# A change to a kernel

A Trainium2 kernel in raw Bass. Each change is traced through the code before it is run; then its result is given, and at the end why.

## The inputs

The reference program's inputs, by name, type and shape:

~~~text
L0_attn_hidden_states: float32 [8, 512, 512]
L0_attn_w_q: float32 [512, 512]
L0_attn_w_kv: float32 [64, 512]
L0_attn_w_proj: float32 [512, 512]
L0_attn_b_proj: float32 [512]
L0_ffn_gate_w: float32 [32, 512]
L0_ffn_gate_bias: float32 [32]
L0_ffn_fc1_w: float32 [256, 512]
L0_ffn_fc2_w: float32 [512, 256]
L0_ffn_w1: float32 [32, 256, 256]
L0_ffn_w2: float32 [32, 256, 256]
L0_ffn_shared_up_w: float32 [1024, 512]
L0_ffn_shared_down_w: float32 [512, 1024]
~~~

## The kernel

This version passes the check below. Parts that the changes do not touch are left out, as marked.

~~~python
import numpy as np
import concourse.bass as bass
from concourse import mybir
from contextlib import ExitStack
F32 = mybir.dt.float32
F32R = mybir.dt.float32r
U32 = mybir.dt.uint32
I32 = mybir.dt.int32
ALU = mybir.AluOpType
ACT = mybir.ActivationFunctionType
AX = mybir.AxisListType
P = 128
B, S, D = 8, 512, 512
T = B * S
TB = S // P
G = T // P
KC = D // P
NH, HD = 16, 32
LAT, INTER, E = 256, 256, 32
NG, GE = 4, 8
TOPG, TOPK = 2, 8
# ... lines 22 to 25 left out
FG = LAT + E
# ... lines 27 to 29 left out
ROW = LAT + E + 1
SPARE = P
BIG = 3.0e38
BASE = 16
# ... lines 34 to 40 left out
HALF_SUMS = 2 * T
# ... lines 42 to 45 left out
def three(pe, out, lhs, rhs, first, last):
    (lh, ll), (rh, rl) = lhs, rhs
    pe.matmul(out, ll, rh, start=first, stop=False)
    pe.matmul(out, lh, rl, start=False, stop=False)
    return pe.matmul(out, lh, rh, start=False, stop=last)
def in_a_row(stages, n, per):
    for s in range(n + max(lag for lag, _ in stages)):
        for lag, step in stages:
            if 0 <= s - lag < n:
                step((s - lag) // per, (s - lag) % per)
def pipeline(eng, stages, turns, per):
# ... lines 57 to 62 left out
            for lag, step in stages:
                step(i, s - lag)
    for s in range(max(lag for lag, _ in stages)):
# ... lines 66 to 72 stand in the diff
        def sem(name):
            return ctx.enter_context(nc.semaphore(name))
        R = 2
        ident = cst[:, COL["ident"]]
        wst = spare[:, 0:KC * FG].rearrange("p (c n) -> p c n", c=KC)
        whi = sb("f_whi", [P, KC, FG], F32R)
# ... lines 79 to 86 stand in the diff
        veps = sb("f_veps", [P, TB])
        half = sb("f_half", [P, TB])
        tmp = sb("f_tmp", [P, TB])
        rstd = sb("f_rstd", [P, TB])
        pt = [ctx.enter_context(nc.psum_tensor(f"f_pt{c}", [P, S], F32)) for c in range(KC)]
        pf = [ctx.enter_context(nc.psum_tensor(f"f_pf{i}", [P, S], F32)) for i in range(TB)]
        passed = sem("f_passed")
        w_in, ident_in, cst_in = sem("f_w_in"), sem("f_ident_in"), sem("f_cst_in")
        x_in = [sem(f"f_x_in{u}") for u in range(R)]
# ... lines 96 to 102 stand in the diff
        xl_saved = [sem(f"f_xl_saved{u}") for u in range(R)]
        block = ctx.enter_context(nc.Block())
# ... lines 105 to 111 stand in the diff
            return isinstance(i, int) and i == 0
        @block.sync
        def _(sp):
            for s_ in xnt_saved:
                sp.sem_inc(s_, 16 * BASE)
            def load(i, u):
                if not first(i):
# ... lines 119 to 136 stand in the diff
            act.dma_start(wst[:, :, :], fc1g).then_inc(w_in, 16)
            act.dma_start(ident, consts[:, COL["ident"]]).then_inc(ident_in, 16)
            act.dma_start(cst[:, P:NCONST], consts[:, P:NCONST]).then_inc(cst_in, 16)
            act.wait_ge(w_in, 16)
            nc.scalar.activation(whi[:, :, :], wst[:, :, :], ACT.Copy).then_inc(whi_made, 1)
            def root(i, u):
                act.wait_ge(veps_made, after(i, u, 1, 1))
# ... lines 144 to 154 stand in the diff
                act.wait_ge(lg_made, after(i, u - R, TB, TB))
                for t in range(TB):
                    act.wait_ge(fc_done, after(i, u, TB, t + 1))
                    nc.scalar.activation(xl[u % R][:, t, :], pf[t][:, 0:FG], ACT.Copy).then_inc(xl_made, 1)
                act.wait_ge(xl_made, after(i, u, TB, TB))
                act.dma_start(rows[bass.ds(i * R * S + u * S, S), 0:LAT].rearrange("(i p) l -> p i l", p=P),
                              xl[u % R][:, :, 0:LAT]).then_inc(xl_saved[u % R], 16)
            in_a_row(((0, root), (1, high), (2, latent)), B, R)
            act.wait_ge(cst_in, 16)
        @block.tensor
        def _(pe):
            pe.sem_inc(xnt_done, BASE)
            pe.sem_inc(fc_done, BASE)
# ... lines 168 to 173 stand in the diff
                        mm = pe.transpose(pt[c][:, t * P:(t + 1) * P], xn[:, t, c * P:(c + 1) * P], ident)
                    mm.then_inc(xnt_done, 1)
            def multiply(i, u):
                if first(i) and u == 0:
                    pe.wait_ge(wlo_made, 1)
                pe.wait_ge(lo_made, after(i, u, KC, KC))
                for t in range(TB):
# ... lines 181 to 187 stand in the diff
        @block.vector
        def _(dve):
            for s_ in (veps_made, xn_made, lo_made, lg_made, chain):
                dve.sem_inc(s_, BASE)
            NC = 3 * TB
            def statistics(i, u):
                dve.wait_ge(x_in[u], i * 16 + 16)
                for t in range(TB):
                    nc.vector.bn_stats(stats[:, t, :], xt[u][:, t, :]).then_inc(chain, 1)
                dve.wait_ge(chain, after(i, u, NC, 4))
                dve.wait_ge(xn_made, after(i, u, TB, 0))
# ... lines 199 to 201 left out
                dve.wait_ge(chain, after(i, u, NC, 8))
                nc.vector.tensor_scalar(veps[:, :], mv[:, :, 1], EPS, None, ALU.add).then_inc(veps_made, 1)
            def normalise(i, u):
                dve.wait_ge(half_made, after(i, u, 1, 1))
                dve.wait_ge(veps_made, after(i, u, 1, 1))
                nc.vector.reciprocal(tmp[:, :], half[:, :]).then_inc(chain, 1)
                dve.wait_ge(chain, after(i, u, NC, 9))
                nc.vector.tensor_tensor(tmp[:, :], tmp[:, :], veps[:, :], ALU.mult).then_inc(chain, 1)
                dve.wait_ge(chain, after(i, u, NC, 10))
                nc.vector.scalar_tensor_tensor(out=tmp[:, :], in0=tmp[:, :], scalar=0.25, in1=half[:, :],
                                               op0=ALU.mult, op1=ALU.add).then_inc(chain, 1)
                dve.wait_ge(chain, after(i, u, NC, 11))
                nc.vector.reciprocal(rstd[:, :], tmp[:, :]).then_inc(chain, 1)
                dve.wait_ge(chain, after(i, u, NC, 12))
                for t in range(TB):
                    dve.wait_ge(xnt_done, after(i, u, TB, t + 1 - TB))
                    nc.vector.tensor_scalar(xn[:, t, :], xt[u][:, t, :], mv[:, t, 0:1], rstd[:, t:t + 1],
# ... lines 219 to 229 stand in the diff
                    dve.wait_ge(xl_made, after(i, u, TB, t + 1))
                    nc.vector.tensor_copy(logits[:, bass.ds(i * R * TB + (u * TB + t), 1), :],
                                          xl[u % R][:, t:t + 1, LAT:FG]).then_inc(lg_made, 1)
            dve.wait_ge(whi_made, 1)
            nc.vector.tensor_tensor(wlo[:, :, :], wst[:, :, :], whi[:, :, :].bitcast(F32), ALU.subtract).then_inc(wlo_made, 1)
            in_a_row(((0, statistics), (1, low), (0, normalise), (2, copy_logits)), B, R)
W = 1024
R = 4
class Routing:
    def __init__(self, nc, sb, sem, weights, bias, logits, rows, slots_sb, pads_sb, empty, xs, experts_dram, shifts_dram, cst,
                 ot, sc, pt, res, rot, row, picked_r, ranks, totals):
        self.nc, self.cst, self.bias, self.rows, self.xs = nc, cst, bias, rows, xs
        self.slots_sb, self.pads_sb, self.empty = slots_sb, pads_sb, empty
        self.experts_dram, self.shifts_dram = experts_dram, shifts_dram
        self.ranks, self.totals = ranks, totals
        self.pieces, self.made = [], {}
        for name, dram, hi, lo in weights:
# ... lines 247 to 273 left out
        self.picked = picked_r.bitcast(F32)
        self.ones_r, self.tri_r = sb("r_ones_r", [P, P], F32R), sb("r_tri", [P, P], F32R)
# ... lines 276 to 294 stand in the diff
    def save_tables(self, sp):
        sp.wait_ge(self.named, 1)
        sp.wait_ge(self.weighed, 1)
        sp.dma_start(self.rows[:, LAT:ROW].rearrange("(g p) r -> p g r", p=P), self.tagged).then_inc(self.tagged_saved, 16)
# ... lines 299 to 305 left out
    def low_parts(self, pool):
        nc, empty = self.nc, self.empty
        nc.gpsimd.memset(empty[:, :], 0.0).then_inc(self.empty_made, 1)
        pool.wait_ge(self.empty_made, 1)
        nc.gpsimd.tensor_copy(empty[:, ROW - 1:ROW].bitcast(U32), self.cst[:, COL["spare"]]).then_inc(self.empty_made, 1)
        pool.wait_ge(self.empty_made, 2)
        pool.dma_start(self.xs[FULL_TILES * P:SLOTS, :].rearrange("(a p) r -> p a r", p=P),
                       empty[:, :].unsqueeze(1).broadcast_to([P, E, ROW])).then_inc(self.tail_sent, 16)
        nc.gpsimd.tensor_copy(self.tagged[:, :, E:E + 1].bitcast(U32), self.cst[:, COL["token"]].unsqueeze(2)).then_inc(self.named, 1)
        for k, (dram, hi, lo, n) in enumerate(self.pieces):
            pool.wait_ge(self.hi_made, k + 1)
            for a in range(0, n, S):
                part = slice(a, a + S)
                last = nc.gpsimd.tensor_tensor(lo[:, part], self.stage[k % R][:, part], hi[:, part].bitcast(F32), ALU.subtract)
            last.then_inc(self.lo_made, 1)
# ... lines 321 to 326 left out
    def high_parts(self, act, first, end):
        for k in range(first, end):
            dram, hi, lo, n = self.pieces[k]
# ... lines 330 to 347 left out
    def choose(self, dve):
# ... lines 349 to 361 left out
        first, second = biased.rearrange("p g (n e) -> p (g n) e", e=GE), None
        large, small = self.large, self.small
        while n:
            to = [a[:, 0:G * NG * n].rearrange("p (m e) -> p m e", e=n) for a in (large, small)]
# ... lines 366 to 375 left out
            first, second = to
# ... lines 377 to 385 left out
        earlier = (self.cst[:, COL["earlier"]].rearrange("p (a b) -> p a b", a=NG).unsqueeze(1)
                   .broadcast_to([P, G, NG, NG]))
# ... lines 388 to 405 left out
    def place(self, dve):
# ... lines 407 to 429 left out
        for h in range(2):
            gs = slice(h * G // 2, (h + 1) * G // 2)
            last = nc.vector.tensor_tensor(inc[:, gs, :], inc[:, gs, :],
# ... lines 433 to 459 left out
    def tables(self, dve):
        nc, link, cst = self.nc, lambda ins: self.link(dve, ins), self.cst
        expert_f, due_f = self.expert_f, self.due_f
        link(nc.vector.tensor_tensor(self.owner, self.end.unsqueeze(1).broadcast_to([P, 6, E]),
                                     cst[:, COL["tile"]].unsqueeze(2).broadcast_to([P, 6, E]), ALU.is_le))
# ... lines 465 to 467 left out
        link(nc.vector.tensor_tensor(due_f, expert_f[:, 0:3], expert_f[:, 3:6], ALU.subtract))
        link(nc.vector.tensor_scalar(due_f, due_f, 2.0, 16.0 * E, ALU.is_ge, ALU.mult))
        link(nc.vector.tensor_tensor(due_f, due_f, cst[:, COL["due"]], ALU.add))
# ... lines 471 to 476 left out
PACE = B * NH * TB // (G // 2)
HC = NH // KC
SHALF = S // 2
# ... lines 480 to 485 stand in the diff
Q_AT = {q_slot(n): n for n in range(1, KC)}
U_ORDER = []
# ... lines 488 to 491 left out
U_ORDER += ["q0", "kv", "vt"]
QK_AT = {"q1": 0, "q2": 1, "q3": 2, "q0": 3, "kv": 4}
# ... lines 494 to 500 stand in the diff
            return ctx.enter_context(nc.sbuf_tensor(name, shape, dt))
        def sem(name):
            return sems.enter_context(nc.semaphore(name))
        def pb(name):
            return ctx.enter_context(nc.psum_tensor(name, [P, S], F32))
        ident = cst[:, COL["ident"]]
        mask = cst[:, COL["mask"]]
        tables = {"q": (cst[:, COL["cosq"]], cst[:, COL["sinq"]]), "k": (cst[:, COL["cosk"]], cst[:, COL["sink"]])}
        (wq_hi, wq_lo), (wkv_hi, wkv_lo), (up_hi, up_lo), (down_hi, down_lo) = [
            [w.rearrange("p (c n) -> p c n", c=c) for w in pair]
            for pair, c in ((wq, KC), (wkv, KC), (wup, KC), (wdown, SC))]
        kv = sb("m_kv", [P, S])
        q = sb("m_q", [P, S])
        rot = sb("m_rot", [P, S])
        qhi = sb("m_qhi", [P, S], F32R)
# ... lines 516 to 523 left out
        pt = sb("m_pt", [P, HC, NSP])
# ... lines 525 to 527 left out
        sq_parts = sb("m_sq_parts", [P, 2, 2, SHALF], F32R)
# ... lines 529 to 539 left out
        qk_copied, hi_made = sem("m_qk_copied"), sem("m_hi_made")
        exp_done, relu_made, sqhi_made = sem("m_exp_done"), sem("m_relu_made"), sem("m_sqhi_made")
        ta_out, tb_out, o_out = sem("m_ta_out"), sem("m_tb_out"), sem("m_o_out")
# ... lines 543 to 549 stand in the diff
        sent = [sem(f"m_sent{u}") for u in range(2)]
        zeroed = sem("m_zeroed")
        pads_sent = sem("m_pads_sent")
        proj_in = sem("m_proj_in")
        routing = Routing(nc, sb, sem, weights, bias, logits, rows, slots_sb, pads_sb, empty, xs, experts_dram, shifts_dram, cst,
                          ot_flat[:, :], sc[:, :, :].rearrange("p a n -> p (a n)"), pt[:, :, :].rearrange("p a n -> p (a n)"),
# ... lines 556 to 560 left out
        def stacked(b, c):
            return b * (2 * NQ) + (16 * BASE + NQ * (c // 2 + c % 2))
        def before(b, c):
            return (b, c - 1) if c else (b - 1, KC - 1)
# ... lines 565 to 573 stand in the diff
                sp.wait_ge(s_done, at(b, NH * TB, HC * TB * (c - 1)))
                def move(j, k, src):
                    sp.dma_start(qs[k * HD:(k + 1) * HD, c % 2, j, :].bitcast(F32),
                                 src[j * HD:(j + 1) * HD, :].bitcast(F32)).then_inc(qs_in[c % 2][j], 16)
                for j in range(HC):
                    move(j, 0, qhi)
                    move(j, 1, qhi)
                    if j == 0:
                        sp.wait_ge(lo_made, at(turn, NQK, QK_AT[f"q{c}"] + 1))
                    move(j, 2, qlo)
# ... lines 584 to 590 stand in the diff
            routing.save_tables(sp)
            sp.sem_inc(tables_saved, 1)
            def turn(b, last):
                stack(b, 1, b)
                sp.wait_ge(saved, b * 32 + 16 * BASE)
                sp.dma_start(res[:, :, :], x[bass.ds(b * S, S), :].rearrange("(i p) d -> p i d", p=P)
                             ).then_inc(res_in, 16)
# ... lines 598 to 605 left out
                    stack(b + 1, 0, b)
            with sp.Fori(0, B - 1) as b:
# ... lines 608 to 614 stand in the diff
            for a in sums:
                pool.dma_start(a[T:T + SPARE, :], empty[:, 0:LAT]).then_inc(zeroed, 16)
            pool.wait_ge(routing.slots_made, 1)
            pool.wait_ge(routing.pads_made, 1)
            pool.wait_ge(routing.tagged_saved, 16)
            pool.wait_ge(routing.tail_sent, 16)
            def load(g):
                pool.dma_start(row[g % 2][:, :], rows[g * P:(g + 1) * P, :]).then_inc(row_in[g % 2], 16)
            def scatter(g, k):
                pool.wait_ge(exp_done, at(g // 2, PACE, 2 * (g % 2 * TOPK + k)))
                pool.sem_inc(pool_passed, 1)
                pool.indirect_dma_start(out=xs, out_offset=bass.IndirectOffsetOnAxis(ap=slots_sb[:, g, k:k + 1], axis=0),
                                        in_=row[g % 2][:, :], in_offset=None).then_inc(sent[g % 2], 16)
            def fill(g):
                pool.indirect_dma_start(out=xs, out_offset=bass.IndirectOffsetOnAxis(ap=pads_sb[:, g:g + 1], axis=0),
# ... lines 630 to 632 left out
            for g in range(G):
                if g % 2 == 0:
                    for a in sums:
                        pool.dma_start(a[g * P:(g + 2) * P, :].rearrange("(g p) l -> p g l", p=P),
                                       empty[:, 0:LAT].unsqueeze(1).broadcast_to([P, 2, LAT])).then_inc(zeroed, 16)
# ... lines 638 to 649 left out
            pool.wait_ge(zeroed, 16 * len(sums) * (1 + G // 2))
            pool.sem_inc(all_sent, 1)
        def act_program(act, load_first_rows):
            for s_ in (exp_done, relu_made, sqhi_made, ta_out, tb_out, o_out):
                act.sem_inc(s_, BASE)
            act.sem_inc(qk_copied, BASE - 2)
            act.sem_inc(hi_made, BASE - 2)
            act.sem_inc(saved, 16 * BASE)
            def copy_out(b, name):
                act.wait_ge(u_done, at(b, NU, U_AT[name] + 1))
                if name == "kv":
                    act.wait_ge(v_made, at(b, 1, 0))
                    act.wait_ge(lo_made, at(b, NQK, QK_AT["kv"] + 1 - NQK))
                else:
                    act.wait_ge(lo_made, at(b, NQK, QK_AT[name] if name in ("q2", "q3") else 0 if name == "q1" else QK_AT["q3"] + 1))
                nc.scalar.activation((kv if name == "kv" else q)[:, :], psU[:, :], ACT.Copy).then_inc(qk_copied, 1)
            def high(b, name):
                act.wait_ge(rotated, at(b, NQK, QK_AT[name] + 1))
                if name == "kv":
                    act.wait_ge(s_done, at(b, NH * TB, NH * TB))
                    nc.scalar.activation(ks[:, :], kv[0:96, :], ACT.Copy).then_inc(hi_made, 1)
                else:
                    c = int(name[1:])
                    bb, cc = before(b if c else b + 1, c)
# ... lines 674 to 679 stand in the diff
            for name in ("q0", "kv"):
                copy_out(-1, name)
            routing.copy_totals(act)
            for name in ("q0", "kv"):
                high(-1, name)
            routing.high_parts(act, n, len(routing.pieces))
            def batch(b, first):
                def exps(h, i):
                    k = h * TB + ROWS.index(i)
# ... lines 689 to 694 left out
                def tb(h):
                    act.wait_ge(t_done, at(b, 3 * NH, 3 * h + 2))
                    nc.scalar.activation(pt[:, h % HC, 512:1024], psT[1][:, :], ACT.Copy).then_inc(tb_out, 1)
                def ta(h, c):
                    act.wait_ge(t_done, at(b, 3 * NH, 3 * h + (1 if c == 0 else 3)))
                    if c == 0:
                        act.wait_ge(pv_done, at(b, KC, h // HC))
                        nc.scalar.activation(pt[:, h % HC, 0:512], psT[0][:, :], ACT.Copy).then_inc(ta_out, 1)
                    else:
                        nc.scalar.activation(pt[:, h % HC, 1024:1280], psT[0][:, 0:256], ACT.Copy).then_inc(ta_out, 1)
# ... lines 705 to 708 left out
                def shared(s):
# ... lines 710 to 712 left out
                    nc.scalar.activation(relu[:, :], psU[:, 0:SHALF], ACT.Relu).then_inc(relu_made, 1)
# ... lines 714 to 716 left out
                for s in range(NSLOT):
# ... lines 718 to 721 left out
                    if s == 2 and not first:
                        store(b - 1, 1, at(b, 8, 0))
                    if s == 1 and first:
                        act.wait_ge(routing.lo_made, len(routing.pieces))
# ... lines 726 to 732 left out
                        high(b, f"q{Q_AT[s - 2]}")
                    if 0 <= t < NH:
                        tb(t)
# ... lines 736 to 741 stand in the diff
                    high(b, "q0")
                    high(b, "kv")
# ... lines 744 to 747 left out
            def store(b, half, added):
                act.wait_ge(y_out, added)
                act.dma_start(partial[bass.ds(b * S + half * SHALF, SHALF), :].rearrange("(i p) d -> p i d", p=P),
                              res[:, 2 * half:2 * half + 2, :]).then_inc(saved, 16)
            for b in range(B):
                batch(b, b == 0)
            store(B - 1, 1, at(B, 8, 0))
        def dve_program(dve):
            dve.sem_inc(rot_step, BASE - 2 * 3)
            dve.sem_inc(rotated, BASE - 2)
            dve.sem_inc(lo_made, BASE - 2)
            dve.sem_inc(v_made, BASE - 1)
            for s_ in (s_out, inv_made, scaled, sq_made, sqlo_made, res_made, y_out):
                dve.sem_inc(s_, BASE)
# ... lines 762 to 777 left out
            def low_part(b, name):
                dve.wait_ge(hi_made, at(b, NQK, QK_AT[name] + 1))
                dve.wait_ge(rotated, at(b, NQK, QK_AT[name] + 1))
                if name == "kv":
                    nc.vector.tensor_tensor(ks[HD:2 * HD, :], kv[HD:2 * HD, :], ks[HD:2 * HD, :].bitcast(F32),
                                            ALU.subtract).then_inc(lo_made, 1)
                else:
                    c = int(name[1:])
                    bb, cc = before(b if c else b + 1, c)
                    for j in range(HC):
                        dve.wait_ge(qs_in[cc % 2][j], stacked(bb, cc))
                    nc.vector.tensor_tensor(qlo[:, :], q[:, :], qhi[:, :].bitcast(F32), ALU.subtract).then_inc(lo_made, 1)
            def place_values(b):
                dve.wait_ge(u_done, at(b, NU, U_AT["vt"] + 1))
                dve.wait_ge(pv_done, at(b, KC, KC))
# ... lines 793 to 798 stand in the diff
            for name in ("q0", "kv"):
                low_part(-1, name)
            place_values(-1)
            routing.place(dve)
            def batch(b, first):
                def mask_and_min(h, i):
                    k = h * TB + ROWS.index(i)
# ... lines 806 to 823 left out
                def shared(s):
# ... lines 825 to 828 left out
                    dve.wait_ge(sqhi_made, at(b, NH, s + 1))
                    dve.wait_ge(y_step, at(b, NH, s - 1))
# ... lines 831 to 836 stand in the diff
                    if 1 <= s <= NH:
                        shared(s - 1)
# ... lines 839 to 843 left out
                    if s in (0, 1) and not first:
# ... lines 845 to 887 left out
            add_result(B, -2)
            add_result(B, -1)
        def pe_program(pe):
            for s_ in (s_done, t_done, pv_done, y_step, y_done):
                pe.sem_inc(s_, BASE)
            pe.sem_inc(u_done, BASE - 3)
# ... lines 894 to 900 left out
                else:
                    pe.wait_ge(qk_copied, at(b, NQK, QK_AT[last] + 1))
# ... lines 903 to 910 stand in the diff
                mm.then_inc(u_done, 1)
            def queries(b, n):
                cols = slice(n * P, (n + 1) * P)
                project(b, f"q{n}", wq_hi[:, :, cols], wq_lo[:, :, cols])
            def turn_values(b):
                bank_free(b, "vt")
                pe.wait_ge(rotated, at(b, NQK, QK_AT["kv"] + 1))
# ... lines 918 to 924 stand in the diff
            routing.rank(pe)
            turn_values(-1)
            def batch(b, first):
                def up(s):
                    tok = slice(s // 8 * SHALF, (s // 8 + 1) * SHALF)
                    cols = slice(s % 8 * P, (s % 8 + 1) * P)
                    bank_free(b, f"up{s}")
                    if first and s == 0:
                        pe.wait_ge(routing.lo_made, routing.made["wup"])
                    for c in range(KC):
                        mm = three(pe, psU[:, 0:SHALF], (up_hi[:, c, cols], up_lo[:, c, cols]),
                                   (xh[:, c, tok], xlo[:, c, tok]), c == 0, c == KC - 1)
                    mm.then_inc(u_done, 1)
                def down(s):
                    if first and s == 0:
                        pe.wait_ge(routing.lo_made, routing.made["wdown"])
# ... lines 941 to 944 left out
                    for i in range(2):
                        tok = slice(i * P, (i + 1) * P)
                        mm = three(pe, psY[i][:, :], (sqhi[:, s % 2, tok], sqlo[:, s % 2, tok]),
                                   (down_hi[:, s % 8, :], down_lo[:, s % 8, :]), s % 8 == 0, s % 8 == 7)
                    mm.then_inc(y_step, 1)
# ... lines 950 to 961 left out
                def transposes(h, g):
# ... lines 963 to 972 left out
                    for bank, j, i in todo:
                        first, query = PTC[j]
                        to = (first + i * P - query) % 512
                        mm = pe.transpose(psT[bank][:, to:to + P], sc[:, h % 2, SPC[i] + j * P:SPC[i] + (j + 1) * P], ident)
                    mm.then_inc(t_done, 1)
                def values(c, key_tiles):
                    last = HC * c + HC - 1
                    for j in key_tiles:
# ... lines 981 to 989 left out
                        first, query = PTC[j]
                        for n in range(HC):
                            mm = pe.matmul(psO[n * HD:(n + 1) * HD, query:S], vals[:, j, :], pt[:, n, first:first + S - query],
# ... lines 993 to 1028 left out
            def attention_result(b, n):
                pe.wait_ge(y_out, at(b, 8, n // 4 * 8 + n % 4 + 3))
                tok = slice(n % 4 * P, (n % 4 + 1) * P)
                for c in range(KC):
                    mm = pe.matmul(psY[n % 2][:, :], ot[:, c, tok], wproj[:, c, :], start=(c == 0), stop=(c == KC - 1))
# ... lines 1034 to 1043 left out
NR = 16
NY = 2 * FLIGHT
PER = SLOT_TILES
NP, RC = 8, 5
FIRST_ROWS = 6
def experts(nc, sems, ends, w1, w2, fc2, cst, experts_dram, shifts_dram, xs, both_sums, sums, partial, out):
    with ExitStack() as ctx:
        def sb(name, shape, dt=F32):
            return ctx.enter_context(nc.sbuf_tensor(name, shape, dt))
        def sem(name):
            return sems.enter_context(nc.semaphore(name))
        def pb(name):
            return ctx.enter_context(nc.psum_tensor(name, [P, S], F32))
# ... lines 1057 to 1067 left out
        fc2_hi, fc2_lo = (sb(f"e_fc2_{n}", [P, LC, D], F32R) for n in ("hi", "lo"))
# ... lines 1069 to 1087 left out
        total_made, turned, yhi_made, ylo_made = sem("e_total_made"), sem("e_turned"), sem("e_yhi_made"), sem("e_ylo_made")
        done, finished, saved = sem("e_done"), sem("e_finished"), sem("e_saved")
        def after(eng, *names):
            for name in names:
                eng.wait_ge(*ends[name])
        def num(i, u, n=0):
            return i * PER + (BASE + u + n)
        def landed(eng, i, u):
            eng.wait_ge(added[u % FLIGHT], i * (16 * PER // FLIGHT) + 16 * (u // FLIGHT + 1))
        def first(i, u, n):
            return isinstance(i, int) and i * PER + u < n
# ... lines 1099 to 1106 left out
        def sp_program(sp):
            after(sp, "q_done")
            def load(k):
# ... lines 1110 to 1137 left out
            for g in range(0, G, 2):
                rows, r = slice(g * P, (g + 2) * P), g // 2 % RC
# ... lines 1140 to 1149 left out
        def act_program(act):
            for s_ in (xt_made, ht_made):
                act.sem_inc(s_, BASE)
            def load(i, u):
# ... lines 1154 to 1251 left out
        def pe_program(pe):
# ... lines 1253 to 1256 left out
            def turn_x(i, u):
                pe.wait_ge(row_in[u % NR], i * (16 * PER // NR) + 16 * (u // NR + 1))
                for c in range(LC):
                    mm = pe.transpose(psX[u % 2][:, c * P:(c + 1) * P], row[u % NR][:, c * P:(c + 1) * P], ident)
# ... lines 1261 to 1264 left out
            def product(i, u, w, out, lhs, done):
                e = expert[u % PER]
                for c in range(LC):
                    mm = pe.matmul(out[u % 2][:, 0:INTER], lhs[u % 2][:, c * P:(c + 1) * P],
# ... lines 1269 to 1274 left out
            def turn_h(i, u):
                pe.wait_ge(relu_made, num(i, u, 1))
                for c in range(IC):
                    mm = pe.transpose(psT[u % 2][:, c * P:(c + 1) * P], relu[u % 2][:, c * P:(c + 1) * P], ident)
# ... lines 1279 to 1286 left out
            def turn(g):
# ... lines 1288 to 1292 left out
                for c in range(LC):
                    mm = pe.transpose(psX[g % 2][:, c * P:(c + 1) * P], total[g % 2][:, c * P:(c + 1) * P], ident)
                mm.then_inc(turned, 1)
            def multiply(g):
# ... lines 1297 to 1303 left out
                for c in range(LC):
                    tok = slice(c * P, (c + 1) * P)
                    mm = three(pe, psY[g % 2][:, :], (yhi[g % 2][:, tok], ylo[g % 2][:, tok]),
# ... lines 1307 to 1314 left out
def constant_table():
# ... lines 1316 to 1326 left out
    xs = (base[None] ** ((t - S // 2) / f(128))[:, None]).astype(f)
    d = p % HD
    cos, sin, xs = (np.asarray(a[:, d % (HD // 2)].T, np.float64) for a in (np.cos(freqs.astype(np.float64)), np.sin(freqs.astype(np.float64)), xs))
    sign = np.where(d < HD // 2, -1.0, 1.0)[:, None]
    w = float(f(HD ** -0.5))
    c[:, COL["cosq"]], c[:, COL["sinq"]] = -w * cos * xs, -w * sign * sin * xs
    c[:, COL["cosk"]], c[:, COL["sink"]] = w * cos / xs, w * sign * sin / xs
# ... lines 1334 to 1337 left out
    c[:, COL["due"]] = 16 * E * np.maximum((tile - 2) // FLIGHT, 0)
    c[:, COL["lane"]] = p[:, None]
# ... lines 1340 to 1347 stand in the diff
    shifts_dram = nc.dram_tensor("tile_shifts", (3 * P,), F32, kind="Internal").ap()
    both_sums = nc.dram_tensor("sums", (2 * HALF_SUMS, LAT), F32, kind="Internal").ap()
    sums = [both_sums[u * HALF_SUMS:(u + 1) * HALF_SUMS, :] for u in range(2)]
    partial = nc.dram_tensor("partial", (T, D), F32, kind="Internal").ap()
# ... lines 1352 to 1357 stand in the diff
            halves = {n: tuple(sb(f"{n}_{h}", [P, w.shape[1]], F32R) for h in ("hi", "lo"))
                      for n, w in (("wq", wq), ("wkv", wkv), ("wup", wup), ("wdown", wdown))}
            halves = {n: tuple(a[:, :] for a in pair) for n, pair in halves.items()}
            slots_sb = sb("slots", [P, G, TOPK], U32)
            pads_sb = sb("pads", [P, E], U32)
            empty = sb("empty", [P, ROW])
            proj = sb("proj", [P, KC, D])
# ... lines 1365 to 1373 stand in the diff
        block = ctx.enter_context(nc.Block())
        @block.sync
        def _(sp):
            attention[0](sp)
            late[0](sp)
        @block.gpsimd
        def _(pool):
            attention[1](pool)
            late[1](pool)
        @block.scalar
        def _(act):
            attention[2](act, late[-1])
# ... lines 1386 to 1428 left out
~~~

## The check

Each version is built for the chip and then run in the instruction-level simulator with its race detector on. The run must end, and the outputs must be finite and agree with the reference within bounds. A version can fail by a data race, a semaphore race, a deadlock, NaN or inf, wrong values, a read of memory that it has not written, or a refusal by the build. The simulator fills memory that was never written with NaN and refuses most reads of bytes that still belong to an earlier tile. The race detector takes semaphore waits and drains, with what follows from them, as order. Queue order serves between TensorE's matmuls and transposes, except in the row-tile case below; on another engine it does not order a compute instruction's write after an earlier compute instruction's read, whatever the distance. It also counts as data races, when nothing orders them, two engines on one PSUM bank and 32-partition quadrant, reads included; two matmuls from different row tiles of one tiling mode into one bank and quadrant; and two Pool instructions in which different Q7 cores both read or both write the same 16 partitions, the cores being counted from each operand's start partition. A wait on an engine's compute instruction covers its earlier compute instructions. Most reads of SBUF or PSUM bytes last written under another tensor's name are refused, padding included.

## Change 1, to the kernel above

~~~diff
--- before.py
+++ after.py
@@ -66,7 +66,7 @@
         for lag, step in stages:
             if s < lag:
                 step(turns, s - lag)
-def front(nc, x, consts, fc1g, xnt_hi, xnt_lo, rows, cst, logits, spare):
+def front(nc, x, consts, fc1g, xnt, rows, cst, logits, spare, turned, kept):
     with ExitStack() as ctx:
         def sb(name, shape, dt=F32):
             return ctx.enter_context(nc.sbuf_tensor(name, shape, dt))
@@ -79,8 +79,10 @@
         wlo = sb("f_wlo", [P, KC, FG], F32R)
         xt = [sb(f"f_xt{u}", [P, TB, D]) for u in range(R)]
         xn = sb("f_xn", [P, TB, D])
+        xf = [a[:, :, :] for a in turned]
         hi = [sb(f"f_hi{u}", [P, KC, S], F32R) for u in range(R)]
         lo = [sb(f"f_lo{u}", [P, KC, S], F32R) for u in range(R)]
+        parts = [kept if u == 0 else (hi[u % R], lo[u % R]) for u in range(B)]
         xl = [sb(f"f_xl{u}", [P, TB, FG]) for u in range(R)]
         stats = sb("f_stats", [P, TB, 6])
         mv = sb("f_mv", [P, TB, 2])
@@ -96,7 +98,7 @@
         chain = sem("f_dve_chain")
         whi_made, wlo_made = sem("f_whi_made"), sem("f_wlo_made")
         veps_made, half_made = sem("f_veps_made"), sem("f_half_made")
-        xn_made, xnt_done = sem("f_xn_made"), sem("f_xnt_done")
+        xn_made, xnt_done, xf_made = sem("f_xn_made"), sem("f_xnt_done"), sem("f_xf_made")
         hi_made, lo_made = sem("f_hi_made"), sem("f_lo_made")
         fc_done, xl_made, lg_made = sem("f_fc_done"), sem("f_xl_made"), sem("f_lg_made")
         xnt_saved = [sem(f"f_xnt_saved{u}") for u in range(R)]
@@ -105,7 +107,7 @@
         def after(i, u, per, n):
             return i * (R * per) + (u * per + BASE + n)
         def stored(i, u):
-            return i * 32 + (16 * BASE + 32 * (u // R + 1))
+            return i * 16 + (16 * BASE + 16 * (u // R + 1))
         def xl_stored(i, u):
             return i * 16 + (16 * BASE + 16 * (u // R + 1))
         def first(i):
@@ -119,18 +121,16 @@
                     sp.wait_ge(xn_made, after(i, u - R, TB, TB))
                 sp.dma_start(xt[u][:, :, :], x[bass.ds(i * R * S + u * S, S), :].rearrange("(i p) d -> p i d", p=P)
                              ).then_inc(x_in[u], 16)
-            def store_halves(i, u):
-                sp.wait_ge(lo_made, after(i, u, KC, KC))
-                for half_of, to in ((hi, xnt_hi), (lo, xnt_lo)):
-                    sp.dma_start(to[bass.ds(i * R + u, 1)].rearrange("a p c s -> (a p) c s"),
-                                 half_of[u % R][:, :, :].bitcast(F32)).then_inc(xnt_saved[u % R], 16)
-            in_a_row(((0, load), (2, store_halves)), B, R)
+            def store_turned(i, u):
+                sp.wait_ge(xf_made, after(i, u, KC, KC))
+                sp.dma_start(xnt[bass.ds(i * R + u, 1)].rearrange("a p c s -> (a p) c s"), xf[u % R]).then_inc(xnt_saved[u % R], 16)
+            in_a_row(((0, load), (2, store_turned)), B, R)
             for u in range(R):
                 sp.wait_ge(xnt_saved[u], stored(B // R - 1, u))
                 sp.wait_ge(xl_saved[u], xl_stored(B // R - 1, u))
         @block.scalar
         def _(act):
-            for s_ in (hi_made, half_made, xl_made):
+            for s_ in (hi_made, half_made, xl_made, xf_made):
                 act.sem_inc(s_, BASE)
             for s_ in xl_saved:
                 act.sem_inc(s_, 16 * BASE)
@@ -144,11 +144,13 @@
                 nc.scalar.activation(half[:, :], veps[:, :], ACT.Sqrt, scale=0.25).then_inc(half_made, 1)
             def high(i, u):
                 act.wait_ge(xnt_done, after(i, u, TB, TB))
+                act.wait_ge(fc_done, after(i, u - R, TB, TB))
+                for c in range(KC):
+                    nc.scalar.activation(parts[u][0][:, c, :], pt[c][:, :], ACT.Copy).then_inc(hi_made, 1)
                 if not first(i):
                     act.wait_ge(xnt_saved[u % R], stored(i, u - R))
-                act.wait_ge(fc_done, after(i, u - R, TB, TB))
                 for c in range(KC):
-                    nc.scalar.activation(hi[u % R][:, c, :], pt[c][:, :], ACT.Copy).then_inc(hi_made, 1)
+                    nc.scalar.activation(xf[u % R][:, c, :], pt[c][:, :], ACT.Copy).then_inc(xf_made, 1)
             def latent(i, u):
                 if not first(i):
                     act.wait_ge(xl_saved[u % R], xl_stored(i, u - R))
@@ -168,6 +170,7 @@
             pe.wait_ge(ident_in, 16)
             def turn(i, u):
                 pe.wait_ge(lo_made, after(i, u, KC, 0))
+                pe.wait_ge(xf_made, after(i, u, KC, 0))
                 for t in range(TB):
                     pe.wait_ge(xn_made, after(i, u, TB, t + 1))
                     for c in range(KC):
@@ -181,7 +184,7 @@
                     pe.wait_ge(xl_made, after(i, u - 1, TB, t + 1))
                     for c in range(KC):
                         tok = slice(t * P, (t + 1) * P)
-                        mm = three(pe, pf[t][:, 0:FG], (hi[u % R][:, c, tok], lo[u % R][:, c, tok]),
+                        mm = three(pe, pf[t][:, 0:FG], (parts[u][0][:, c, tok], parts[u][1][:, c, tok]),
                                    (whi[:, c, :], wlo[:, c, :]), c == 0, c == KC - 1)
                     mm.then_inc(fc_done, 1)
             in_a_row(((1, turn), (2, multiply)), B, R)
@@ -219,11 +222,9 @@
                                             ALU.subtract, ALU.mult).then_inc(xn_made, 1)
             def low(i, u):
                 dve.wait_ge(fc_done, after(i, u - R, TB, TB))
-                if not first(i):
-                    dve.wait_ge(xnt_saved[u % R], stored(i, u - R))
                 for c in range(KC):
                     dve.wait_ge(hi_made, after(i, u, KC, c + 1))
-                    nc.vector.tensor_tensor(lo[u % R][:, c, :], pt[c][:, :], hi[u % R][:, c, :].bitcast(F32),
+                    nc.vector.tensor_tensor(parts[u][1][:, c, :], pt[c][:, :], parts[u][0][:, c, :].bitcast(F32),
                                             ALU.subtract).then_inc(lo_made, 1)
             def copy_logits(i, u):
                 for t in range(TB):
@@ -276,19 +277,16 @@
         self.landed = [sem(f"r_landed{r}") for r in range(R)]
         self.hi_made, self.lo_made = sem("r_hi_made"), sem("r_lo_made")
         self.chain, self.b_in, self.exp_made, self.picked_made = sem("r_dve_chain"), sem("r_b_in"), sem("r_exp_made"), sem("r_picked_made")
-        self.counted, self.ones_made, self.rounded, self.x_in = sem("r_counted"), sem("r_ones_made"), sem("r_rounded"), sem("r_x_in")
+        self.counted, self.ones_made, self.rounded = sem("r_counted"), sem("r_ones_made"), sem("r_rounded")
         self.totals_copied = sem("r_totals_copied")
         self.empty_made, self.tail_sent = sem("r_empty_made"), sem("r_tail_sent")
         self.weighed, self.tagged_saved, self.named = sem("r_weighed"), sem("r_tagged_saved"), sem("r_named")
         self.slots_made, self.pads_made = sem("r_slots_made"), sem("r_pads_made")
         self.expert_made, self.expert_saved = sem("r_expert_made"), sem("r_expert_saved")
         self.linked = 0
-    def load_inputs(self, sp, halves):
+    def load_inputs(self, sp):
         sp.dma_start(self.bia, self.bias.partition_broadcast(P)).then_inc(self.b_in, 16)
         for k, (dram, hi, lo, n) in enumerate(self.pieces):
-            if k == self.made["wq"]:
-                for to, src in halves:
-                    sp.dma_start(to[:, :, :].bitcast(F32), src[0]).then_inc(self.x_in, 16)
             if k >= R:
                 sp.wait_ge(self.lo_made, k - R + 1)
             sp.dma_start(self.stage[k % R][:, 0:n], dram).then_inc(self.landed[k % R], 16)
@@ -480,6 +478,7 @@
 ROWS = [3, 2, 1, 0]
 SPC = [0, 128, 384, 768]
 NSP = 10 * P
+TOKENS_AT = [11, 17]
 PTC = {0: (0, 0), 1: (512, 128), 3: (896, 384), 2: (1024, 256)}
 def q_slot(n):
     return (n - 1) * HC
@@ -494,7 +493,7 @@
 NQK = len(QK_AT)
 NU = len(U_ORDER)
 U_AT = {n: k for k, n in enumerate(U_ORDER)}
-def middle(nc, sems, x, bproj, xnt_hi, xnt_lo, xh, xlo, rows, wq, wkv, wproj, wup, wdown, cst, slots_sb, pads_sb, empty, xs, sums, partial,
+def middle(nc, sems, x, bproj, xnt, xh, xlo, rows, wq, wkv, wproj, wup, wdown, cst, slots_sb, pads_sb, empty, xs, sums, partial,
            logits, ot_flat, bias, experts_dram, shifts_dram, wproj_dram, weights):
     with ExitStack() as ctx:
         def sb(name, shape, dt=F32):
@@ -543,7 +542,8 @@
         rot_step, rotated, lo_made, v_made = sem("m_rot_step"), sem("m_rotated"), sem("m_lo_made"), sem("m_v_made")
         s_out, inv_made, scaled = sem("m_s_out"), sem("m_inv_made"), sem("m_scaled")
         sq_made, sqlo_made, res_made, y_out = sem("m_sq_made"), sem("m_sqlo_made"), sem("m_res_made"), sem("m_y_out")
-        xh_in, xlo_in, bp_in, res_in = sem("m_xh_in"), sem("m_xlo_in"), sem("m_bp_in"), sem("m_res_in")
+        x_in = [sem(f"m_x_in{h}") for h in range(2)]
+        xh_made, xlo_made, bp_in, res_in = sem("m_xh_made"), sem("m_xlo_made"), sem("m_bp_in"), sem("m_res_in")
         qs_in = [[sem(f"m_qs_in{u}_{j}") for j in range(HC)] for u in range(2)]
         saved = sem("m_saved")
         row_in = [sem(f"m_row_in{u}") for u in range(2)]
@@ -565,9 +565,8 @@
         def sp_program(sp):
             def load_tokens(b, h):
                 tok = slice(h * SHALF, (h + 1) * SHALF)
-                for to, src, landed in ((xh, xnt_hi, xh_in), (xlo, xnt_lo, xlo_in)):
-                    sp.dma_start(to[:, :, tok].bitcast(F32),
-                                 src[bass.ds(b, 1)].rearrange("a p c s -> (a p) c s")[:, :, tok]).then_inc(landed, 16)
+                sp.dma_start(xlo[:, :, tok].bitcast(F32),
+                             xnt[bass.ds(b, 1)].rearrange("a p c s -> (a p) c s")[:, :, tok]).then_inc(x_in[h], 16)
             def stack(b, c, turn):
                 sp.wait_ge(hi_made, at(turn, NQK, QK_AT[f"q{c}"] + 1))
                 sp.sem_inc(sp_passed, 1)
@@ -584,7 +583,7 @@
             for j in range(HC):
                 sp.sem_inc(qs_in[0][j], 16 * BASE - NQ)
                 sp.sem_inc(qs_in[1][j], 16 * BASE)
-            routing.load_inputs(sp, ((xh, xnt_hi), (xlo, xnt_lo)))
+            routing.load_inputs(sp)
             stack(0, 0, -1)
             sp.dma_start(wproj[:, :, :].rearrange("p c n -> p (c n)"), wproj_dram).then_inc(proj_in, 16)
             sp.dma_start(bp[:, :], bproj.partition_broadcast(P)).then_inc(bp_in, 16)
@@ -608,7 +607,7 @@
                 turn(b, False)
             turn(B - 1, True)
             for landed, value in (*((a, stacked(B - 1, 2 + u)) for u in range(2) for a in qs_in[u]),
-                                  (xh_in, 32 * (B - 1)), (xlo_in, 32 * (B - 1))):
+                                  *((a, 16 * (B - 1)) for a in x_in)):
                 sp.wait_ge(landed, value)
         def pool_program(pool):
             routing.low_parts(pool)
@@ -674,6 +673,10 @@
                     for j in range(HC):
                         act.wait_ge(qs_in[cc % 2][j], stacked(bb, cc))
                     nc.scalar.activation(qhi[:, :], q[:, :], ACT.Copy).then_inc(hi_made, 1)
+            def high_tokens(b, h):
+                tok = slice(h * SHALF, (h + 1) * SHALF)
+                act.wait_ge(x_in[h], b * 16)
+                nc.scalar.activation(xh[:, :, tok], xlo[:, :, tok].bitcast(F32), ACT.Copy).then_inc(xh_made, 1)
             n = routing.made["wup"]
             routing.exponentials(act)
             routing.high_parts(act, 0, n)
@@ -736,6 +739,8 @@
                         ta(t, 2)
                     if s in Q_AT:
                         copy_out(b, f"q{Q_AT[s]}")
+                    if b < B - 1 and s in TOKENS_AT:
+                        high_tokens(b + 1, TOKENS_AT.index(s))
                 if b < B - 1:
                     copy_out(b, "q0")
                     copy_out(b, "kv")
@@ -793,6 +798,11 @@
                 nc.vector.tensor_copy(vals[:, :, :],
                                       psU[:, :].rearrange("p (t n) -> p t n", n=P)[:, :, 3 * HD:4 * HD]
                                       ).then_inc(v_made, 1)
+            def low_tokens(b, h):
+                tok = slice(h * SHALF, (h + 1) * SHALF)
+                dve.wait_ge(xh_made, 2 * b + h - 1)
+                nc.vector.tensor_tensor(xlo[:, :, tok], xlo[:, :, tok].bitcast(F32), xh[:, :, tok].bitcast(F32),
+                                        ALU.subtract).then_inc(xlo_made, 1)
             routing.choose(dve)
             for name in ("q0", "kv"):
                 rotate(-1, name)
@@ -831,6 +841,10 @@
                     nc.vector.tensor_tensor(sqlo[:, s % 2, :], sq[:, :], sqhi[:, s % 2, :].bitcast(F32),
                                             ALU.subtract).then_inc(sqlo_made, 1)
                 for s in range(NSLOT):
+                    if b < B - 1 and s - 1 == TOKENS_AT[0]:
+                        low_tokens(b + 1, 0)
+                    if b < B - 1 and s == TOKENS_AT[1]:
+                        low_tokens(b + 1, 1)
                     if s < NH:
                         mask_and_min(s, ROWS[0])
                         mask_and_min(s, ROWS[1])
@@ -903,8 +917,7 @@
             def project(b, name, whi, wlo):
                 bank_free(b, name)
                 if name == "q0" and b >= 0:
-                    pe.wait_ge(xh_in, b * 32 + 32)
-                    pe.wait_ge(xlo_in, b * 32 + 32)
+                    pe.wait_ge(xlo_made, 2 * b + 2)
                 for c in range(KC):
                     mm = three(pe, psU[:, :], (whi[:, c, :], wlo[:, c, :]), (xh[:, c, :], xlo[:, c, :]),
                                c == 0, c == KC - 1)
@@ -918,7 +931,6 @@
                 for i in range(TB):
                     mm = pe.transpose(psU[:, i * P:(i + 1) * P], kv[:, i * P:(i + 1) * P], ident)
                 mm.then_inc(u_done, 1)
-            pe.wait_ge(routing.x_in, 32)
             pe.wait_ge(routing.lo_made, routing.made["wq"])
             queries(-1, 0)
             project(-1, "kv", wkv_hi, wkv_lo)
@@ -1340,8 +1352,7 @@
     c[:, COL["spare"]] = 4 * HALF_SUMS + p[:, None]
     return c
 def build(nc, x, w_fc1_gate, gate_bias, wq, wkv, wproj, bproj, wup, wdown, w1, w2, wfc2, consts, out):
-    xnt_hi = nc.dram_tensor("xnt_hi", (B, P, KC, S), F32, kind="Internal").ap()
-    xnt_lo = nc.dram_tensor("xnt_lo", (B, P, KC, S), F32, kind="Internal").ap()
+    xnt = nc.dram_tensor("xnt", (B, P, KC, S), F32, kind="Internal").ap()
     rows = nc.dram_tensor("rows", (T, ROW), F32, kind="Internal").ap()
     slot_rows = nc.dram_tensor("slot_rows", (SLOTS, ROW), F32, kind="Internal").ap()
     experts_dram = nc.dram_tensor("tile_experts", (NTABLE,), I32, kind="Internal").ap()
@@ -1352,6 +1363,8 @@
     with ExitStack() as ctx:
         cst = ctx.enter_context(nc.sbuf_tensor("cst", [P, NCONST], F32))
         sems = ctx.enter_context(ExitStack())
+        with ExitStack() as before:
+            turned = [before.enter_context(nc.sbuf_tensor(f"turned{u}", [P, KC, S], F32)) for u in range(2)]
         with ExitStack() as inner:
             def sb(name, shape, dt=F32):
                 return inner.enter_context(nc.sbuf_tensor(name, shape, dt))
@@ -1365,9 +1378,9 @@
             xh, xlo = (sb(n, [P, KC, S], F32R) for n in ("xh", "xlo"))
             ot = sb("ot", [P, KC * S])
             logits = ot[:, 0:G * E].rearrange("p (g e) -> p g e", e=E)
-            front(nc, x, consts, w_fc1_gate, xnt_hi, xnt_lo, rows, cst, logits,
-                  proj[:, :, :].rearrange("p c n -> p (c n)"))
-            attention = middle(nc, sems, x, bproj, xnt_hi, xnt_lo, xh, xlo, rows, halves["wq"], halves["wkv"], proj, halves["wup"], halves["wdown"],
+            front(nc, x, consts, w_fc1_gate, xnt, rows, cst, logits,
+                  proj[:, :, :].rearrange("p c n -> p (c n)"), turned, (xh, xlo))
+            attention = middle(nc, sems, x, bproj, xnt, xh, xlo, rows, halves["wq"], halves["wkv"], proj, halves["wup"], halves["wdown"],
                    cst, slots_sb, pads_sb, empty, slot_rows, sums, partial, logits, ot, gate_bias, experts_dram, shifts_dram, wproj,
                    [(n, w, *halves[n]) for n, w in (("wkv", wkv), ("wq", wq), ("wup", wup), ("wdown", wdown))])
         late = experts(nc, sems, attention[-1], w1, w2, wfc2, cst, experts_dram, shifts_dram, slot_rows, both_sums, sums, partial, out)
~~~

### Trace

1. Hunks in order.
- `front`: takes `xnt`, `turned`, `kept`.
- Buffers: `xf` is the two `turned` tensors, `parts` a list of B pairs.
- New semaphore `xf_made`; `stored` drops from 32 to 16 per store.
- `store_turned`: one DMA of `xf[u % R]`, replacing two.
- ACT: BASE for `xf_made`; `high` writes `parts[u][0]` and then `xf` from `pt[c]`.
- PE: `turn` waits on `xf_made`; `multiply` reads `parts`.
- DVE: `low` writes `parts[u][1]` and loses its `xnt_saved` wait.
- `Routing`: no `x_in`, no load of `xh`/`xlo`.
- `TOKENS_AT = [11, 17]`; `middle` takes `xnt`.
- `middle`: `x_in[h]`, `xh_made`, `xlo_made`; `load_tokens` fills only `xlo`; `high_tokens` on ACT, `low_tokens` on DVE; PE waits on `xlo_made`.
- `build`: one DRAM `xnt`; `turned` allocated in a closed `before` stack.

2. Does `turned` collide with something live in the front? It is 2 x 4 x 512 x 4 = 16384 bytes per partition, released before `inner` opens. The first tensors of `inner` are `halves`, beginning with `wq` hi and lo. By `queries`, `wq` has four columns blocks of 128 for each of four chunks, so 8192 bytes each, 16384 together. The released range is thus the `wq` halves, which `high_parts` and `low_parts` write only in `middle`. `wst` lies in `proj`, which is later. Use of a handle after its stack has closed also occurs for `attention[0](sp)`, run after `inner` closes. SP waits for `xnt_saved[u]` at `stored(3, u)` before its front program ends, so the DMA reads are finished there.

3. Store counts. `in_a_row(..., B, R)` calls `step((s - lag) // per, (s - lag) % per)`; with n = 8 and per = 2, i is 0..3 and u is 0..1. Each `xnt_saved[u]` starts at 256 and receives 16 per i. `stored(3, u)` = 48 + 256 + 16 = 320 = 256 + 4 x 16. `high` at i = 1 waits for `stored(1, u - 2)` = 16 + 256 + 0 = 272, the store of i = 0. The reuse of `xf[u]` is ordered.

4. `xf_made` counts. It starts at 16 and gains 4 per batch. `turn(0, 0)` waits for 16, `turn(0, 1)` for 20, `turn(3, 1)` for 24 + 4 + 16 = 44, which is 7 batches x 4 + 16. `store_turned(0, 0)` waits for 20, all four copies. So PE does not rewrite `pt` before ACT has taken both copies and, through `lo_made`, DVE has read it. PE against the readers is closed.

5. Are the two readers of `pt[c]` ordered against each other? Each `pt[c]` is [P, 512] fp32, 2 KiB, one whole bank on all four quadrants. In the first batch ACT runs `nc.scalar.activation(parts[u][0][:, c, :], pt[c][:, :], ACT.Copy).then_inc(hi_made, 1)` for c = 0..3, then at once `nc.scalar.activation(xf[u % R][:, c, :], pt[c][:, :], ACT.Copy).then_inc(xf_made, 1)` for c = 0..3. The only wait between is on `xnt_saved`, skipped for i = 0; later it names a DMA of an earlier batch.

6. DVE in `low(0, 0)` waits on `fc_done` at after(0, -2, 4, 4) = -8 + 16 + 4 = 12, already met by the 16, and on `hi_made` at 17, 18, 19, 20; then it reads `pt[c][:, :]`. `hi_made` orders ACT's first copy of bank c before the DVE read. Nothing on ACT waits for `lo_made` before the second copy, and nothing on DVE waits for `xf_made`. For c = 3, DVE is released at 20, as ACT goes on to `xf`; for every c the ACT `xf` read and the DVE subtraction read one bank and all its quadrants with no path between them. The Trainium skill, on PSUM, counts a ScalarE read with a VectorE read of one bank and quadrant as a collision, and the check includes reads. The old code had only one ACT read per bank, closed by `hi_made`.

7. Could timing hide it? ACT does c = 0..3 twice and DVE follows roughly one bank behind the first pass, so actual overlap in the same bank may be small. The detector takes waits as order, though, not distance, so the pair stays unordered in every batch.

8. What does `parts` hold? `parts[u]` is indexed with u in {0, 1}, although the list has B entries. `parts[0]` is `kept`, so batches 0, 2, 4 and 6 all write `xh` and `xlo`. The overwrite is ordered by `fc_done` at after(i, u - R, TB, TB), so it is no race. At the end `xh`/`xlo` hold batch 6.

9. Who needs them? `queries(-1, 0)` and `project(-1, "kv", ...)` in `middle` read `xh` and `xlo` as batch 0, as does `up` in batch 0. The removed code loaded `src[0]`; nothing printed reloads it. Batch 0 would therefore be computed from batch 6's tokens: finite and wrong. That is a second certain fault, seen only when outputs are compared.

10. Middle counts. `x_in[h]` gains 16 per load of batches 1..7; `high_tokens(b + 1, h)` waits for 16(b + 1), and the end waits for 112 = 16 x 7. `xh_made` runs 1, 2, 3, ...; `low_tokens(1, 0)` waits for 1, `low_tokens(1, 1)` for 2. `project(0, "q0")` waits for 2, both halves. Last, b + 1 = 7: `low_tokens(7, 1)` waits for 14. All agree.

11. Reuse of `xlo` and `xh` halves in `middle`: the DMA's release stands in SP lines left out, so whether PE's reads are finished cannot be settled here. If they gate the DMA, ACT's wait on `x_in[h]` passes that order on to `xh`, and `xh_made` to DVE. `NSLOT` is left out too, so that slot 17 exists is not shown.

12. Weighing. Steps 5 and 6 give an unordered ACT and DVE read of the same PSUM bank in the first front batch, on any schedule. Step 8 gives wrong values at the end, which are met later. The forecast is a data race by PSUM bank conflict on `pt[c]`, with wrong values as the failure if the detector somehow let that pass.

Verdict before the run: it fails with a data race (chance of passing: 3 in 100).

### Result

The version failed with a data race.

~~~text
PsumBankConflict: PSUM bank conflict (core 0): DVE READ(f_pt0) and the earlier Activation READ(f_pt0) both use PSUM bank 0, partitions 0-31, and nothing orders them: the earlier instruction is Activation instruction #11 and engine DVE is only synchronized with Activation instructions through #7.
Prior Instruction I-111 : ACT Activation out=[dt.float32@turned0_set:[[2048, 128], [1, 512]]] in=[dt.float32@f_pt0_set:[[512, 128], [1, 512]], 0, 1, 0] func=ActivationFunctionType.Copy  update:S[f_xf_made]++1
Current Instruction I-961 : DVE TensorTensor wait:S[f_hi_made]>=17 out=[dt.float32r@xlo_set:[[2048, 128], [1, 512]]] in=[dt.float32@f_pt0_set:[[512, 128], [1, 512]], dt.float32@xh_set:[[2048, 128], [1, 512]]] op=AluOpType.subtract  update:S[f_lo_made]++1
~~~

## Trying a fix

Step 6 found it: Activation #11 is the `xf` copy of `f_pt0`, and DVE, released by `f_hi_made` >= 17, knows Activation only through #7. ACT must wait for `lo_made` before its second reads. The patch also mends step 8's `parts[u]`, whose batch index is `i * R + u`.

~~~diff
--- before.py
+++ after.py
@@ -147,7 +147,8 @@
                 act.wait_ge(fc_done, after(i, u - R, TB, TB))
                 for c in range(KC):
-                    nc.scalar.activation(parts[u][0][:, c, :], pt[c][:, :], ACT.Copy).then_inc(hi_made, 1)
+                    nc.scalar.activation(parts[i * R + u][0][:, c, :], pt[c][:, :], ACT.Copy).then_inc(hi_made, 1)
                 if not first(i):
                     act.wait_ge(xnt_saved[u % R], stored(i, u - R))
+                act.wait_ge(lo_made, after(i, u, KC, KC))
                 for c in range(KC):
                     nc.scalar.activation(xf[u % R][:, c, :], pt[c][:, :], ACT.Copy).then_inc(xf_made, 1)
@@ -185,5 +186,5 @@
                     for c in range(KC):
                         tok = slice(t * P, (t + 1) * P)
-                        mm = three(pe, pf[t][:, 0:FG], (parts[u][0][:, c, tok], parts[u][1][:, c, tok]),
+                        mm = three(pe, pf[t][:, 0:FG], (parts[i * R + u][0][:, c, tok], parts[i * R + u][1][:, c, tok]),
                                    (whi[:, c, :], wlo[:, c, :]), c == 0, c == KC - 1)
                     mm.then_inc(fc_done, 1)
@@ -225,5 +226,5 @@
                 for c in range(KC):
                     dve.wait_ge(hi_made, after(i, u, KC, c + 1))
-                    nc.vector.tensor_tensor(parts[u][1][:, c, :], pt[c][:, :], parts[u][0][:, c, :].bitcast(F32),
+                    nc.vector.tensor_tensor(parts[i * R + u][1][:, c, :], pt[c][:, :], parts[i * R + u][0][:, c, :].bitcast(F32),
                                             ALU.subtract).then_inc(lo_made, 1)
             def copy_logits(i, u):
~~~

Every DVE read of `pt` now ends before ACT reads it for `xf`. The DVE subtraction needs only `hi_made` and older `fc_done` counts, so the wait closes no cycle. `kept` then receives batch 0 alone, and batches 1 to 7 alternate between the `hi` and `lo` pairs. The remaining risk lies in `middle`, where left-out SP lines gate the reuse of `xlo`, and slot 17 rests on a left-out `NSLOT`. A pass is likely. Chance of passing: 82 in 100.

The patched version passed the check.

The run shows that the simulator's detector finds no race in the patched version, which was not run on a chip. The patch cures the fault, though coarsely: a wait per chunk, for the count of DVE's read of that chunk, would order each pair as well. "ACT must wait for `lo_made`" is too strong; DVE could wait for `xf_made`. "Needs only `hi_made` and older `fc_done` counts" omits `statistics`, ahead in DVE's queue. The `parts` hunks had no run of their own. The doubts on `middle` rested on left-out lines.

## Why change 1 failed

The rule is in the check and in the Trainium skill's PSUM page: two engines on one bank and quadrant conflict, reads included, unless something orders them. Before change 1 ACT read each bank once per batch, and `hi_made` put that read before DVE's.

The second fault has a rule of its own: `in_a_row(..., B, R)` calls each stage with u of 0 or 1, so a list with one entry per batch has to be indexed by `i * R + u`.

The PSUM page measured ScalarE and VectorE reads colliding on trn2 with wrong data, so on a chip an overlap of the two can raise `PSUM_COLLISION` and return wrong data; whether they overlap here was not run.

The trace in hindsight. The forecast before the first run was right. Steps 5 and 6 decided it, and the failing run named the pair that they found.

Step 7's remark that overlap "may be small" is a guess; no run shows it. Step 11 rested on left-out lines, the release of the token loads and `NSLOT`; the pass of the patched version closes those doubts for the simulator only.

Steps 8 and 9 hold by the code: in the failing version batches 0, 2, 4 and 6 share `kept`. Its wrong values were never seen in a run, since the race came first and the patched version mended both faults at once.

To carry over. When a change adds an access to a PSUM bank on one engine, a read included, check that every access of another engine to that bank and quadrant is ordered against the new one too, in either direction, and not just against an earlier access whose semaphore it waits on.
